# A change to a kernel

A Trainium2 kernel in raw Bass. Each change is traced through the code before it is run; then its result is given, and at the end why.

## The inputs

The reference program's inputs, by name, type and shape:

~~~text
x: float32 [3327, 256]
adj: float32 [3327, 3327]
L0_gnn_W1: float32 [256, 64]
L0_gnn_W2: float32 [64, 64]
L0_gnn_W3: float32 [256, 64]
L0_gnn_U1: float32 [2, 256, 256]
L0_gnn_U2: float32 [2, 256, 256]
L0_gnn_U3: float32 [2, 256, 256]
L0_gnn_gamma: float32 [256]
L0_gnn_beta: float32 [256]
L2_gnn_W: float32 [256]
L3_gnn_weight: float32 [256, 256]
L3_gnn_bias: float32 [256]
~~~

## The kernel

This version passes the check below. Parts that the changes do not touch are left out, as marked.

~~~python
from contextlib import ExitStack
import concourse.bass as bass
from concourse import mybir
F32, F16, I32 = mybir.dt.float32, mybir.dt.float16, mybir.dt.int32
ALU = mybir.AluOpType
ACT = mybir.ActivationFunctionType
AX = mybir.AxisListType
P = 128
N = 3327
T = (N + P - 1) // P
NP = T * P
D = 256
DK = 64
HALF = T // 2
CH = HALF * P
LC = 512
NLC = (NP + LC - 1) // LC
STEPS = 2
LN_EPS = 1e-5
P_NUC = 0.9
SCALE_A = 256.0
SCALE_P = 4096.0
SCALE_U = 64.0
T_LOW, T_HIGH = 2.5e-5, 1.1
HALVINGS = (3, 5)
AHEAD = (14.0, 30.0)
T_START = (1e-3, 2.5e-4)
SEG = (13, 26)
SORTED = (24, 72)
EXACT = 42
HALF_ULP = 1.001 * 2.0 ** -24
SLACK = 1.002
BIG = 1e5
def graph_kernel(nc, x, adj_t, adj_n, W1, W2, W3, U1, U2, U3, gamma, beta, wl2, wl3, bias, out):
    ctx = ExitStack()
    with ctx:
        def sb(name, shape, dt=F32):
            return ctx.enter_context(nc.sbuf_tensor(name, shape, dt))
        def sem(name):
            return ctx.enter_context(nc.semaphore(name))
        def dram(name, shape, dt):
            return nc.dram_tensor(name, shape, dt, kind="Internal").ap()
# ... lines 43 to 46 left out
        da_h = dram("da_h", [T, P, 2, CH], F16)
        da_l = dram("da_l", [T, P, 2, CH], F16)
        m0h = sb("m0h", [P, T, D + 2], F16)
        m0l = sb("m0l", [P, T, D], F16)
        wide = sb("wide", [P, 4 * T * D // 2])
        fbh = wide[:, 0:T * D].bitcast(F16).rearrange("p (t c) -> p t c", t=T)
        fbl = wide[:, T * D:2 * T * D].bitcast(F16).rearrange("p (t c) -> p t c", t=T)
        xr = wide[:, 0:T * D].rearrange("p (t c) -> p t c", t=T)
        yr = wide[:, T * D:2 * T * D].rearrange("p (t c) -> p t c", t=T)
        csum = xr[:, :, D // 2:D]
        m1 = wide[:, T * D:2 * T * D].bitcast(F16).rearrange("p (s t c) -> p s t c", s=2, t=T)
        q_s = sb("q_s", [P, NP], F16)
        k_h = sb("k_h", [P, NP], F16)
        k_l = sb("k_l", [P, NP], F16)
        e = sb("e", [P, NP])
        xt_h = e[:, :].bitcast(F16).rearrange("p (d n) -> p d n", d=2)
        pb = sb("pb", [P, 2, NP], F16)
        xt_l = pb
        win = pb[:, :, :].rearrange("p s n -> p (s n)").bitcast(F32)
        mask = pb[:, 0, :].rearrange("p (b c) -> p b c", b=2)
        pt = sb("pt", [P, 2, T, P], F16)
        a32 = sb("a32", [P, 2, CH])
        a_h = sb("a_h", [P, 2, CH], F16)
        a_l = sb("a_l", [P, 2, CH], F16)
        dump = sb("dump", [P, NP], F16)
        u_h = sb("u_h", [P, 12, D], F16)
        u_l = sb("u_l", [P, 12, D], F16)
        ut = sb("ut", [P, 3, 2, 4, P], F16)
        r6h = sb("r6h", [P, 6 * D], F16)
        r6l = sb("r6l", [P, 6 * D], F16)
        r2h, r2l = r6h[:, 3 * D:6 * D], r6l[:, 3 * D:6 * D]
# ... lines 78 to 120 left out
        def psum(name, cols=LC):
            return ctx.enter_context(nc.psum_tensor(name, [P, cols], F32))
# ... lines 123 to 130 left out
        consts_made = sem("consts_made")
        wq_hi, wq_split, u_hi, u_lo = sem("wq_hi"), sem("wq_split"), sem("u_hi"), sem("u_lo")
        var_ready, std_ready = sem("var_ready"), sem("std_ready")
        relu_ready, m0_hi, m0_lo = sem("relu_ready"), sem("m0_hi"), sem("m0_lo")
        h_out = sem("h_out")
        m0_in = sem("m0_in")
        xt_ready, xt_hi, xt_lo = sem("xt_ready"), sem("xt_hi"), sem("xt_lo")
        tp_ready, tp_taken = sem("tp_ready"), sem("tp_taken")
        pt_made = sem("pt_made")
        prj_ready, prj_taken = sem("prj_ready"), sem("prj_taken")
        logit_ready, logit_taken = sem("logit_ready"), sem("logit_taken")
        negmax_ready, exp_done = sem("negmax_ready"), sem("exp_done")
        flag_ready, flags_summed = sem("flag_ready"), sem("flags_summed")
        kept_ready, ph_done, pl_done = sem("kept_ready"), sem("ph_done"), sem("pl_done")
        attn_ready, attn_taken = sem("attn_ready"), sem("attn_taken")
        a_in = [sem("a_in0"), sem("a_in1")]
        a_out = [sem("a_out0"), sem("a_out1")]
        halves_in = [sem("halves_in0"), sem("halves_in1")]
        hi_done, lo_done, col_done = sem("hi_done"), sem("lo_done"), sem("col_done")
        chunk_used = sem("chunk_used")
        s_taken = sem("s_taken")
        fb_made = sem("fb_made")
        xa_out = sem("xa_out")
        h_in, y_made, y_out = sem("h_in"), sem("y_made"), sem("y_out")
        r6_in, z_ready = sem("r6_in"), sem("z_ready")
        cnt_taken, root_ready = sem("cnt_taken"), sem("root_ready")
        op_made = sem("op_made")
        g_ready, g_made = sem("g_ready"), sem("g_made")
        row_made, row_out = sem("row_made"), sem("row_out")
        def wait(eng, s, v):
            if not (isinstance(v, int) and v <= 0):
                eng.wait_ge(s, v)
        def dma_wait(sp, s, v):
            wait(sp, s, v)
            if not isinstance(v, int):
                sp.sem_inc(sp_steps, 1)
        def chunk(pass_no, i, b):
            return 2 * T * pass_no + 2 * i + b
        def split_no(pass_no, i, b):
            return chunk(pass_no - (1 if pass_no > 1 else 0), i, b)
        PG = (2 * T + 7) // 8
        UG = 3
        def group(s, i, g, operands=False):
            if s == 0:
                return PG * i + g
            return PG * T + (PG + UG) * i + (PG if operands else 0) + g
        LAST_GROUP = PG * T + (PG + UG) * T
        def rows(d, i):
            return d[bass.ts(i, P), :]
        def tiles(d):
            return d.rearrange("(t p) c -> p t c", p=P)
        wst = e[:, 0:5 * P]
        w3_s = dump[:, 0:4 * D].bitcast(F32).rearrange("p (d c) -> p d c", d=2)
        ust = pt[:, :, :, :].rearrange("p s t c -> p (s t c)").bitcast(F32)[:, 0:12 * D]
        block = ctx.enter_context(nc.Block())
        @block.sync
        def _(sp):
            def load_a(pass_no, i, b):
                g = split_no(pass_no, i, b)
                src = adj_n if pass_no == 4 else adj_t
                dma_wait(sp, hi_done, g - 1)
                dma_wait(sp, lo_done, g - 1)
                if pass_no == 0:
                    dma_wait(sp, col_done, g - 1)
                elif pass_no == 2 and isinstance(i, int) and i == 0:
                    dma_wait(sp, col_done, 2 * T)
                sp.dma_start(a32[:, b, :], src[i, :, b, :]).then_inc(a_in[b], 16)
            sp.dma_start(xr, tiles(x)).then_inc(x_in, 16)
            w5 = wst.rearrange("p (a c) -> p a c", a=5)
            for dup in range(2):
                half = slice(dup * DK, (dup + 1) * DK)
                sp.dma_start(w5[:, 0:2, half], W1.rearrange("(d p) c -> p d c", p=P)).then_inc(w_in, 16)
                sp.dma_start(w5[:, 2:4, half], W3.rearrange("(d p) c -> p d c", p=P)).then_inc(w_in, 16)
                sp.dma_start(w5[0:DK, 4, half], W2).then_inc(w_in, 16)
                sp.dma_start(w5[DK:P, 4, half], W2).then_inc(w_in, 16)
            for dst, src in ((gam, gamma), (bet, beta), (w2r, wl2), (bia, bias)):
                sp.dma_start(dst[:, :], src.partition_broadcast(P)).then_inc(w_in, 16)
            sp.dma_start(w3_s[:, :, :], wl3.rearrange("(d p) c -> p d c", p=P)).then_inc(w_in, 16)
            for s in range(STEPS):
                for n, U in enumerate((U1, U2, U3)):
                    first = (3 * s + n) * 2 * D
                    sp.dma_start(ust[:, first:first + 2 * D].rearrange("p (d c) -> p d c", d=2),
                                 U[s].rearrange("(d p) c -> p d c", p=P)).then_inc(u_in, 16)
            for b in range(2):
                load_a(0, 0, b)
            dma_wait(sp, m0_lo, 1)
            sp.dma_start(tiles(d_h), xr).then_inc(h_out, 16)
# ... lines 218 to 220 left out
            def halves_out(i):
                for b in range(2):
                    dma_wait(sp, hi_done, chunk(0, i, b) + 1)
                    dma_wait(sp, lo_done, chunk(0, i, b) + 1)
                    sp.dma_start(da_h[i, :, b, :], a_h[:, b, :]).then_inc(a_out[b], 16)
                    sp.dma_start(da_l[i, :, b, :], a_l[:, b, :]).then_inc(a_out[b], 16)
            def load_halves(i):
                for b in range(2):
                    dma_wait(sp, chunk_used, chunk(1, i, b) - 1)
                    sp.dma_start(a_h[:, b, :], da_h[i, :, b, :]).then_inc(halves_in[b], 16)
                    sp.dma_start(a_l[:, b, :], da_l[i, :, b, :]).then_inc(halves_in[b], 16)
            def attention_rows_out(i):
                dma_wait(sp, attn_taken, i + 1)
                sp.dma_start(rows(dx_h, i), r2h[:, 2 * D:3 * D]).then_inc(xa_out, 16)
                sp.dma_start(rows(dx_l, i), r2l[:, 2 * D:3 * D]).then_inc(xa_out, 16)
            def next_chunks(s, i):
                last = isinstance(i, int) and i == T - 1
                for b in range(2):
                    load_a(s + 1 if last else s, 0 if last else i + 1, b)
            def step0(i):
                if not (isinstance(i, int) and i == T - 1):
                    next_chunks(0, i)
                halves_out(i)
                if not (isinstance(i, int) and i == 0):
                    attention_rows_out(i - 1)
            step0(0)
            step0(1)
            with sp.Fori(2, T - 1) as i:
                step0(i)
            step0(T - 1)
# ... lines 251 to 258 left out
            def hidden_in(i):
                dma_wait(sp, y_made, i)
                sp.dma_start(stage[:, 0, 0:D], rows(d_h, i)).then_inc(h_in, 16)
            def operands_before(i):
                dma_wait(sp, z_ready, i)
                sp.dma_start(r6h[:, 0:2 * D], fbh[:, i, :]).then_inc(r6_in, 16)
                sp.dma_start(r6l[:, 0:2 * D], fbl[:, i, :]).then_inc(r6_in, 16)
                sp.dma_start(r6h[:, 2 * D:3 * D], m0h[:, i, 0:D]).then_inc(r6_in, 16)
                sp.dma_start(r6l[:, 2 * D:3 * D], m0l[:, i, :]).then_inc(r6_in, 16)
            def y_rows_out(i):
                dma_wait(sp, y_made, i + 1)
                sp.dma_start(rows(d_y, i), stage[:, 1, 0:D]).then_inc(y_out, 16)
            def step1(i):
                first, last = (isinstance(i, int) and i == n for n in (0, T - 1))
                if first:
                    dma_wait(sp, fb_made, 1)
                    dma_wait(sp, m0_in, 32)
                else:
                    hidden_in(i - 1)
                if last:
                    for b in range(2):
                        load_a(2, 0, b)
                else:
                    load_halves(i + 1)
                operands_before(i)
                if not first:
                    y_rows_out(i - 1)
            step1(0)
            step1(1)
            with sp.Fori(2, T - 1) as i:
                step1(i)
            step1(T - 1)
            hidden_in(T - 1)
            y_rows_out(T - 1)
            dma_wait(sp, y_out, 16 * T)
            sp.dma_start(xr, tiles(x)).then_inc(x_in, 16)
            sp.dma_start(yr, tiles(d_y)).then_inc(x_in, 16)
            def result_out(i):
                dma_wait(sp, row_made, i + 1)
                sp.dma_start(rows(out, i), xr[:, i, :]).then_inc(row_out, 16)
            for pass_no in (2, 3, 4):
                def layer(i, pass_no=pass_no):
                    if not (pass_no == 4 and isinstance(i, int) and i == T - 1):
                        next_chunks(pass_no, i)
                    if not (isinstance(i, int) and i == 0):
                        if pass_no == 4:
                            result_out(i - 1)
                layer(0)
                layer(1)
                with sp.Fori(2, T - 1) as i:
                    layer(i)
                layer(T - 1)
            result_out(T - 1)
            dma_wait(sp, row_out, 16 * T)
        @block.gpsimd
        def _(pool):
            pool.memset(ident[:, :], 0.0)
            pool.memset(unit[:, :], 0.0)
            pool.memset(m0h[:, :, D:D + 2], 1.0)
            pool.memset(flag[:, :], 0.0)
            pool.memset(all_ones[:, :], 1.0)
            pool.memset(pen[:, :], 0.0)
            pool.memset(eps[:, :], LN_EPS)
            pool.drain()
            pool.affine_select(out=unit[:, :], in_=unit[:, :], compare_op=ALU.not_equal, fill=1.0,
                               base=0, pattern=[[-1, P]], channel_multiplier=1)
            pool.affine_select(out=ident[:, :], in_=ident[:, :], compare_op=ALU.not_equal, fill=SCALE_A,
                               base=0, pattern=[[-1, P]], channel_multiplier=1).then_inc(consts_made, 1)
            pool.wait_ge(h_out, 48)
            pool.memset(csum, 0.0)
            pool.drain()
            with pool.Fori(0, T) as i:
                for b in range(2):
                    half = slice(b * HALF, (b + 1) * HALF)
                    pool.wait_ge(a_in[b], 16 * (i + 1))
                    pool.tensor_tensor(csum[:, half, :], csum[:, half, :],
                                       a32[:, b, :].rearrange("p (t c) -> p t c", t=HALF),
                                       ALU.add).then_inc(col_done, 1)
        @block.scalar
        def _(act):
            def split_hi(pass_no, i, b):
                act.wait_ge(a_in[b], 16 * (T * (pass_no - (1 if pass_no > 1 else 0)) + i + 1))
                if pass_no == 0:
                    wait(act, a_out[b], 32 * i)
                wait(act, chunk_used, chunk(pass_no, i, b) - 1)
                act.activation(a_h[:, b, :], a32[:, b, :], ACT.Copy, scale=SCALE_A).then_inc(hi_done, 1)
            def roots(n):
                act.wait_ge(var_ready, n)
                act.activation(rstd[:, :], mean[:, :, 1], ACT.Sqrt, bias=eps[:, 0:1]).then_inc(std_ready, 1)
            def operand_hi(n, src):
                act.wait_ge(relu_ready, n)
                act.activation(m0h[:, :, 0:D], src, ACT.Copy).then_inc(m0_hi, 1)
            act.wait_ge(w_in, 16 * 13)
            act.activation(wq_h[:, :, :].rearrange("p a c -> p (a c)"), wst, ACT.Copy, scale=SCALE_U)
            act.activation(w3_h[:, :, :], w3_s[:, :, :], ACT.Copy, scale=SCALE_U).then_inc(wq_hi, 1)
            act.wait_ge(consts_made, 1)
            roots(1)
            operand_hi(1, xr)
            act.wait_ge(u_in, 16 * 6)
            act.activation(u_h[:, :, :].rearrange("p a c -> p (a c)"), ust, ACT.Copy, scale=SCALE_U).then_inc(u_hi, 1)
            def take_group(n, dst, width=8 * P):
                act.wait_ge(tp_ready, n[0] + 1)
                act.activation(dst, tp[n[1] % 2][:, 0:width], ACT.Copy).then_inc(tp_taken, 1)
            def take_weights(s, i):
                wait(act, attn_ready, s * T + i)
                flat = pt[:, :, :, :].rearrange("p s t c -> p (s t c)")
                for g in range(PG):
                    w = min(8 * P, 2 * NP - g * 8 * P)
                    take_group((group(s, i, g), g), flat[:, g * 8 * P:g * 8 * P + w], w)
                act.drain().then_inc(pt_made, 1)
            def take_operands(i):
                wait(act, z_ready, i)
                for g in range(UG):
                    take_group((group(1, i, g, True), g), ut[:, g, :, :, :].rearrange("p s b c -> p (s b c)"))
            def take_xt(s):
                if s == 0:
                    act.wait_ge(wq_split, 1)
                with act.Fori(0, HALF) as j:
                    for b in range(2):
                        t = 2 * j + b
                        act.wait_ge(xt_ready, T * s + t + 1)
                        act.activation(xt_h[:, :, bass.ts(t, P)],
                                       accs[b][:, 0:2 * P].rearrange("p (d c) -> p d c", d=2),
                                       ACT.Copy).then_inc(xt_hi, 1)
            for s in range(STEPS):
                take_xt(s)
                if s == 0:
                    act.wait_ge(u_lo, 1)
                def scores(i, s=s):
                    if s == 0:
                        for b in range(2):
                            split_hi(s, i, b)
                    act.wait_ge(negmax_ready, s * T + i + 1)
                    for b in range(2):
                        cols = slice(b * CH, min((b + 1) * CH, N))
                        act.activation(e[:, cols], e[:, cols], ACT.Exp, bias=col["negmax"],
                                       accum_out=zm[:, 0, b:b + 1]).then_inc(exp_done, 1)
                    if not (isinstance(i, int) and i == 0):
                        take_weights(s, i - 1)
                        if s == 1:
                            take_operands(i - 1)
                    for b in range(2):
                        cols = slice(b * CH, (b + 1) * CH)
                        act.wait_ge(kept_ready, 2 * (s * T + i) + b + 1)
                        act.activation(pb[:, 0, cols], e[:, cols], ACT.Copy, scale=SCALE_P).then_inc(ph_done, 1)
                scores(0)
                scores(1)
                with act.Fori(2, T) as i:
                    scores(i)
                take_weights(s, T - 1)
                if s == 1:
                    take_operands(T - 1)
            for b in range(2):
                split_hi(2, 0, b)
            roots(2)
            roots(3)
            operand_hi(2, yr)
            act.wait_ge(var_ready, 4)
            act.activation(dis[:, :], rcs[:, :], ACT.Sqrt).then_inc(std_ready, 1)
            for pass_no in (2, 3, 4):
                def root(i, pass_no=pass_no):
                    if pass_no == 2:
                        act.wait_ge(cnt_taken, i + 1)
                        act.activation(col["cnt"], stage[:, 1, D:D + 1], ACT.Sqrt).then_inc(root_ready, 1)
                    if pass_no < 4:
                        act.wait_ge(var_ready, 4 + T * (pass_no - 2) + i + 1)
                        act.activation(rstd[:, 0:1], mean[:, 0, 1:2], ACT.Sqrt, bias=eps[:, 0:1]).then_inc(std_ready, 1)
                def take_hidden(i):
                    wait(act, g_ready, i)
                    take_group((LAST_GROUP + i, 0), ut[:, 0, 0, :, :].rearrange("p b c -> p (b c)"), 4 * P)
                def layer(i, pass_no=pass_no):
                    split_hi(pass_no, i, 0)
                    if pass_no == 3 and not (isinstance(i, int) and i < 2):
                        take_hidden(i - 2)
                    split_hi(pass_no, i, 1)
                    root(i - 1)
                layer(1)
                layer(2)
                with act.Fori(3, T) as i:
                    layer(i)
                if pass_no == 3:
                    take_hidden(T - 2)
                if pass_no < 4:
                    split_hi(pass_no + 1, 0, 0)
                root(T - 1)
                if pass_no == 3:
                    take_hidden(T - 1)
                if pass_no < 4:
                    split_hi(pass_no + 1, 0, 1)
        @block.vector
        def _(v):
            def ts(*a, **k):
                return v.tensor_scalar(*a, **k)
            def split_lo(pass_no, i, b):
                g = split_no(pass_no, i, b)
                v.wait_ge(hi_done, g + 1)
                v.scalar_tensor_tensor(a_l[:, b, :], a32[:, b, :], SCALE_A, a_h[:, b, :],
                                       ALU.mult, ALU.subtract).then_inc(lo_done, 1)
            def batched_stats(src, n):
                stats = cand[:, 0:6 * T].rearrange("p (t k) -> p t k", t=T)
                with v.Fori(0, T) as t:
                    v.bn_stats(stats[:, t, :], src[:, t, :])
                v.drain()
                apart, within = srt[:, 0:T], ex[:, 0:T]
                v.tensor_tensor(mean[:, :, 0], stats[:, :, 1], stats[:, :, 4], ALU.add)
                v.tensor_tensor(apart, stats[:, :, 1], stats[:, :, 4], ALU.subtract)
                v.tensor_tensor(within, stats[:, :, 2], stats[:, :, 5], ALU.add)
                v.drain()
                ts(mean[:, :, 0], mean[:, :, 0], 0.5, None, ALU.mult)
                v.scalar_tensor_tensor(apart, apart, 0.25, apart, ALU.mult, ALU.mult)
                v.drain()
                v.scalar_tensor_tensor(mean[:, :, 1], within, 1 / D, apart, ALU.mult, ALU.add)
                v.drain().then_inc(var_ready, 1)
                v.wait_ge(std_ready, n)
                v.reciprocal(rstd[:, :], rstd[:, :])
                v.drain()
            def apply(dst, src):
                with v.Fori(0, T) as t:
                    ts(dst[:, t, :], src[:, t, :], mean[:, t, 0:1], rstd[:, bass.ds(t, 1)], ALU.subtract, ALU.mult)
                v.drain()
            v.wait_ge(wq_hi, 1)
# ... lines 480 to 492 left out
            def projections(s):
                qh, ql = dump[0:DK, 0:LC], dump[0:DK, LC:2 * LC]
                if s == 1:
                    v.wait_ge(pt_made, T)
                with v.Fori(0, HALF) as j:
                    for b in range(2):
                        t = 2 * j + b
# ... lines 500 to 521 left out
            def take_logits(s, i):
                v.drain()
                for c in range(NLC):
                    w = min(LC, N - c * LC)
                    v.wait_ge(logit_ready, NLC * (s * T + i) + c + 1)
                    ts(e[:, c * LC:c * LC + w], lg[c % 3][:, 0:w], 1.0, None, ALU.mult, ALU.max,
                       accum_out=cmx[:, c:c + 1]).then_inc(logit_taken, 1)
                v.drain()
                v.reduce_max(col["negmax"], cmx[:, 0:NLC], AX.X)
                v.drain()
                ts(col["negmax"], col["negmax"], -1.0, None, ALU.mult).then_inc(negmax_ready, 1)
            def mass_above(t, dst):
                v.scalar_tensor_tensor(dump[:, 0:N], e[:, 0:N], t, e[:, 0:N], ALU.is_gt, ALU.mult, accum_out=dst)
                v.drain()
            def compare():
                ts(gg[:, 0:1], mass, col["c"], None, ALU.is_ge)
                ts(gg[:, 1:2], mass, col["c"], None, ALU.is_lt)
            def narrow():
                v.tensor_tensor(t2[:, :], gg[:, :], mf[:, :], ALU.mult)
                v.scalar_tensor_tensor(t3[:, :], gg[:, :], BIG, mf[:, :], ALU.mult, ALU.add)
                v.drain()
                v.tensor_tensor(lf[:, :], lf[:, :], t2[:, :], ALU.max)
                v.tensor_tensor(hf[:, :], hf[:, :], t3[:, :], ALU.min)
            def interpolate(ahead):
                v.drain()
                v.scalar_tensor_tensor(col["w"], lf[:, 0:1], -ahead, col["c"], ALU.mult, ALU.add)
                v.tensor_tensor(col["wf"], hf[:, 1:2], lf[:, 1:2], ALU.subtract)
                v.tensor_tensor(col["wd"], lf[:, 0:1], hf[:, 0:1], ALU.subtract)
# ... lines 550 to 559 left out
            def exact_path():
                v.memset(lf[:, 0:1], T_LOW)
                v.drain()
                with v.Fori(0, EXACT):
                    v.tensor_tensor(mid, lf[:, 0:1], hf[:, 0:1], ALU.add)
                    v.drain()
# ... lines 566 to 587 left out
            def drop_surplus():
                ts(dump[:, :], e[:, :], col["t"], 2.0, ALU.is_equal, ALU.mult)
                ts(col["inv"], col["t"], HALF_ULP, None, ALU.mult)
                ts(col["q1"], col["m"], -2.0, None, ALU.mult)
                v.drain()
                v.tensor_tensor(col["inv"], col["inv"], col["t"], ALU.add)
                v.drain()
                v.tensor_tensor_scan(win[:, 0:NP], dump[:, :], col["inv"].broadcast_to([P, NP]), col["q1"],
                                     ALU.add, ALU.min)
                v.drain()
                v.scalar_tensor_tensor(dump[:, :], win[:, 0:NP], col["t"], e[:, :], ALU.max, ALU.is_le)
                v.drain()
            def find_threshold(s, i, midway=lambda: None):
# ... lines 601 to 603 left out
                K = HALVINGS[s] + 2
# ... lines 605 to 690 left out
                if s == 0:
# ... lines 692 to 697 left out
                    for b in range(2):
# ... lines 699 to 701 left out
                        v.drain().then_inc(kept_ready, 1)
                else:
                    with v.If(worst > 8191):
                        exact_path()
                    drop_surplus()
# ... lines 707 to 711 left out
            def weights_lo(s, i):
                for b in range(2):
                    cols = slice(b * CH, (b + 1) * CH)
                    v.wait_ge(ph_done, 2 * (s * T + i) + b + 1)
                    v.scalar_tensor_tensor(pb[:, 1, cols], e[:, cols], SCALE_P, pb[:, 0, cols],
                                           ALU.mult, ALU.subtract).then_inc(pl_done, 1)
            def take_s(s, i):
                v.drain()
                v.wait_ge(chunk_used, chunk(s, i, 1) + 1)
                acc = accs[0]
                if s == 0:
                    one = bass.ds(i, 1)
                    ts(col["deg"], acc[:, D:D + 1], SCALE_A * 1e-12, None, ALU.max)
                    v.drain()
                    v.reciprocal(rrs[:, one], col["deg"])
# ... lines 727 to 729 left out
                    v.scalar_tensor_tensor(fbl[:, i, 0:D], acc[:, 0:D], rrs[:, one], fbh[:, i, 0:D],
                                           ALU.mult, ALU.subtract).then_inc(s_taken, 1)
                else:
                    one = bass.ds(i, 1)
                    wait(v, z_ready, i)
# ... lines 735 to 741 left out
            def norm_factor():
                v.drain()
                v.tensor_tensor(col["Zk"], zk[:, 0:1], zk[:, 1:2], ALU.add)
                v.drain()
                ts(col["rz"], col["Zk"], SCALE_P, None, ALU.mult)
                v.drain()
                v.reciprocal(col["rz"], col["rz"])
                v.drain()
            def take_attention(s, i):
                v.wait_ge(attn_ready, s * T + i + 1)
                if s == 0:
                    wait(v, xa_out, 32 * i)
                ts(r2h[:, 2 * D:3 * D], acc_p[:, 0:D], col["rz"], None, ALU.mult)
                v.drain()
                v.scalar_tensor_tensor(r2l[:, 2 * D:3 * D], acc_p[:, 0:D], col["rz"], r2h[:, 2 * D:3 * D],
                                       ALU.mult, ALU.subtract).then_inc(attn_taken, 1)
                v.drain()
            def take_z(i):
                v.drain()
                v.wait_ge(z_ready, i + 1)
                v.wait_ge(h_in, 16 * (i + 1))
                wait(v, y_out, 16 * i)
                v.scalar_tensor_tensor(stage[:, 1, 0:D], acc_z[:, 0:D], 1 / SCALE_U, stage[:, 0, 0:D],
                                       ALU.mult, ALU.add).then_inc(y_made, 1)
            for s in range(STEPS):
                if s == 1:
# ... lines 768 to 771 left out
                    v.drain()
                    ts(rcs[:, :], rcs[:, :], SCALE_A, None, ALU.mult)
                    v.drain()
                    v.reciprocal(rcs[:, :], rcs[:, :])
# ... lines 776 to 779 left out
                    v.drain()
                    with v.Fori(0, T) as i:
                        one = bass.ds(i, 1)
                        v.tensor_tensor(stage[:, 0, 0:D], fbh[:, i, 0:D], fbl[:, i, 0:D], ALU.add)
# ... lines 784 to 793 left out
                def head(i, s=s):
                    take_logits(s, i)
                    if s == 0:
                        for b in range(2):
                            split_lo(s, i, b)
                    v.drain()
                head(0)
# ... lines 801 to 805 left out
                def tile(i, s=s):
                    head(i)
                    if s == 1:
                        if not (isinstance(i, int) and i == 1):
                            take_z(i - 2)
                        take_s(s, i - 1)
                    find_threshold(s, i, lambda: take_attention(s, i - 1))
                    norm_factor()
                    weights_lo(s, i)
                    if s == 0:
                        take_s(s, i)
                tile(1)
                if s == 1:
                    tile(2)
                with v.Fori(3 if s == 1 else 2, T) as i:
                    tile(i)
                if s == 1:
                    take_z(T - 2)
                    take_s(s, T - 1)
                take_attention(s, T - 1)
                if s == 1:
                    take_z(T - 1)
            def chunk_lo(pass_no, i, b):
                if pass_no == 2:
                    v.wait_ge(hi_done, split_no(pass_no, i, b) + 1)
                    ts(mask[:, b, :], a32[:, b, :], 0.0, None, ALU.is_gt)
                split_lo(pass_no, i, b)
            for b in range(2):
                chunk_lo(2, 0, b)
            v.wait_ge(x_in, 48)
            batched_stats(yr, 2)
            apply(yr, yr)
            v.tensor_tensor(yr, yr, gam[:, None, :].broadcast_to([P, T, D]), ALU.mult)
            v.drain()
            v.tensor_tensor(yr, yr, bet[:, None, :].broadcast_to([P, T, D]), ALU.add)
            v.drain()
            v.tensor_tensor(xr, xr, yr, ALU.add)
            v.drain()
            batched_stats(xr, 3)
            apply(yr, xr)
            flat = wide[:, T * D:2 * T * D]
            ts(flat, flat, 0.0, None, ALU.max).then_inc(relu_ready, 1)
# ... lines 848 to 851 left out
            for pass_no in (2, 3, 4):
                def take(i, pass_no=pass_no):
                    v.drain()
                    v.wait_ge(chunk_used, chunk(pass_no, i, 1) + 1)
                    if pass_no == 2:
                        v.tensor_copy(stage[:, 1, 0:D + 1], accs[1][:, 0:D + 1])
                        v.tensor_copy(stage[:, 0, 0:D + 1], accs[0][:, 0:D + 1]).then_inc(s_taken, 1)
                        v.drain().then_inc(cnt_taken, 1)
                    elif pass_no == 3:
                        v.scalar_tensor_tensor(xr[:, i, :], accs[0][:, 0:D], 1 / SCALE_A, xr[:, i, :],
                                               ALU.mult, ALU.add).then_inc(s_taken, 1)
                    else:
                        ts(stage[:, 0, 0:D], accs[0][:, 0:D], dis[:, bass.ds(i, 1)], 1 / SCALE_A, ALU.mult,
                           ALU.mult).then_inc(s_taken, 1)
                    v.drain()
                def finish(i, pass_no=pass_no):
                    v.drain()
                    if pass_no == 4:
                        v.tensor_tensor(xr[:, i, :], xr[:, i, :], bia[:, :], ALU.add)
                        v.drain()
                        v.tensor_tensor(xr[:, i, :], xr[:, i, :], stage[:, 0, 0:D], ALU.add).then_inc(row_made, 1)
                        return
                    if pass_no == 2:
                        v.wait_ge(root_ready, i + 1)
                        ts(col["cnt"], col["cnt"], 1e-12, None, ALU.max)
                        v.drain()
                        v.reciprocal(col["inv"], col["cnt"])
                        v.drain()
                        ts(col["inv"], col["inv"], SCALE_A, None, ALU.mult)
                        v.drain()
                        v.scalar_tensor_tensor(stage[:, 0, 0:D + 1], stage[:, 1, 0:D + 1], col["inv"],
                                               stage[:, 0, 0:D + 1], ALU.mult, ALU.add)
                        v.drain()
                        v.reciprocal(col["deg"], stage[:, 0, D:D + 1])
                        v.drain()
                        v.scalar_tensor_tensor(xr[:, i, :], stage[:, 0, 0:D], col["deg"], xr[:, i, :],
                                               ALU.mult, ALU.add)
                        v.drain()
                    v.bn_stats(bst[:, 0:6], xr[:, i, :])
                    v.drain()
                    v.bn_aggr(mean[:, 0, :], bst[:, 0:6])
                    v.drain().then_inc(var_ready, 1)
                    v.wait_ge(std_ready, 4 + T * (pass_no - 2) + i + 1)
                    v.reciprocal(col["inv"], rstd[:, 0:1])
                    v.drain()
                    ts(stage[:, 1, 0:D], xr[:, i, :], mean[:, 0, 0:1], col["inv"], ALU.subtract, ALU.mult)
                    v.drain()
                    if pass_no == 2:
                        v.scalar_tensor_tensor(stage[:, 1, 0:D], stage[:, 1, 0:D], 0.0, w2r[:, :],
                                               ALU.max, ALU.mult)
                        v.drain()
                        v.tensor_copy(m1[:, 0, i, :], stage[:, 1, 0:D])
                        v.drain()
                        v.tensor_tensor(m1[:, 1, i, :], stage[:, 1, 0:D], m1[:, 0, i, :],
                                        ALU.subtract).then_inc(op_made, 1)
                    else:
                        wait(v, tp_ready, LAST_GROUP + i)
                        ts(r2h[:, 0:D], stage[:, 1, 0:D], 0.0, None, ALU.max)
                        v.drain()
                        v.scalar_tensor_tensor(r2l[:, 0:D], stage[:, 1, 0:D], 0.0, r2h[:, 0:D],
                                               ALU.max, ALU.subtract).then_inc(op_made, 1)
                def weighted(i):
                    v.drain()
                    v.wait_ge(g_ready, i + 1)
                    ts(stage[:, 1, 0:D], acc_x[:, 0:D], dis[:, bass.ds(i, 1)], 1 / SCALE_U, ALU.mult, ALU.mult)
                    v.drain()
                    v.tensor_copy(m0h[:, i, 0:D], stage[:, 1, 0:D])
                    v.drain()
                    v.tensor_tensor(m0l[:, i, :], stage[:, 1, 0:D], m0h[:, i, 0:D], ALU.subtract)
                    v.drain().then_inc(g_made, 1)
                def layer(i, pass_no=pass_no):
                    chunk_lo(pass_no, i, 0)
                    take(i - 1)
                    chunk_lo(pass_no, i, 1)
                    if pass_no == 3 and not (isinstance(i, int) and i < 2):
                        weighted(i - 2)
                    finish(i - 1)
                layer(1)
                with v.Fori(2, T) as i:
                    layer(i)
                take(T - 1)
                if pass_no == 3:
                    weighted(T - 2)
                if pass_no < 4:
                    chunk_lo(pass_no + 1, 0, 0)
                finish(T - 1)
                if pass_no == 3:
                    weighted(T - 1)
                if pass_no < 4:
                    chunk_lo(pass_no + 1, 0, 1)
        @block.tensor
        def _(pe):
            mm = pe.matmul
            def three(out, wh, wl, mh, ml, start, stop):
                mm(out, wh, mh, start=start, stop=False)
                mm(out, wh, ml, start=False, stop=False)
                return mm(out, wl, mh, start=False, stop=stop)
            def projections(s):
                if s == 0:
                    pe.wait_ge(m0_lo, 1)
                else:
                    pe.wait_ge(m0_in, 32)
                def transposed(t, b):
                    wait(pe, xt_hi, T * s + t - 1)
                    wait(pe, xt_lo, T * s + t - 1)
                    for bank, src in ((accs[b], m0h), (lg[b], m0l)):
                        for d in range(2):
                            last = mm(bank[:, d * P:(d + 1) * P], src[:, t, d * P:(d + 1) * P], unit[:, :],
                                      start=True, stop=True)
                    last.then_inc(xt_ready, 1)
                transposed(0, 0)
                transposed(1, 1)
                with pe.Fori(1, HALF) as j:
                    for b in range(2):
                        transposed(2 * j + b, b)
                pe.wait_ge(xt_hi, T * (s + 1))
                pe.wait_ge(xt_lo, T * (s + 1))
                for c in range(NLC):
# ... lines 970 to 982 left out
                    three(acc_p[:, 0:w], wq_h[0:DK, 4, :], wq_l[0:DK, 4, :], dump[0:DK, 0:w],
                          dump[0:DK, LC:LC + w], True, True).then_inc(prj_ready, 1)
            def logits(s, i):
                for c in range(NLC):
                    w = min(LC, N - c * LC)
                    n = NLC * (s * T + i) + c
                    if c < 3:
                        wait(pe, logit_taken, NLC * (s * T + i))
                    else:
                        pe.wait_ge(logit_taken, n - 2)
                    mm(lg[c % 3][:, 0:w], q_s[:, bass.ts(i, P)], k_h[:, c * LC:c * LC + w], start=True, stop=False)
                    mm(lg[c % 3][:, 0:w], q_s[:, bass.ts(i, P)], k_l[:, c * LC:c * LC + w], start=False,
                       stop=True).then_inc(logit_ready, 1)
            def start_group(n, place):
                wait(pe, tp_taken, n - (1 if place > 0 else 0))
            def attention(s, i):
                pe.wait_ge(ph_done, 2 * (s * T + i + 1))
                pe.wait_ge(pl_done, 2 * (s * T + i + 1))
                for g in range(PG):
                    start_group(group(s, i, g), g)
# ... lines 1003 to 1012 left out
            def sum_flags(s, i):
                pe.wait_ge(flag_ready, s * T + i + 1)
                mm(acc_p[:, 0:2], all_ones[:, :], flag[:, :], start=True, stop=True).then_inc(flags_summed, 1)
            def adjacency(pass_no, i):
                wait(pe, s_taken, T * pass_no + i)
                acc = accs[0]
                if pass_no == 0:
                    mm(acc[:, 0:D + 1], ident[:, :], m0h[:, i, 0:D + 1], start=True, stop=False)
                    mm(acc[:, 0:D], ident[:, :], m0l[:, i, :], start=False, stop=False)
                if pass_no == 1:
                    mm(acc[:, :], ident[:, :], fbh[:, i, :], start=True, stop=False)
                    mm(acc[:, :], ident[:, :], fbl[:, i, :], start=False, stop=False)
                for b in range(2):
                    g = chunk(pass_no, i, b)
                    if pass_no == 1:
                        pe.wait_ge(halves_in[b], 32 * (i + 1))
                    else:
                        pe.wait_ge(hi_done, split_no(pass_no, i, b) + 1)
                        pe.wait_ge(lo_done, split_no(pass_no, i, b) + 1)
                    for k in range(HALF):
                        kt = b * HALF + k
                        wh, wl = a_h[:, b, k * P:(k + 1) * P], a_l[:, b, k * P:(k + 1) * P]
                        width = (D + 1, 2 * D, D + 1, D, D)[pass_no]
                        mh, ml = {
# ... lines 1037 to 1041 left out
                        }[pass_no]
                        narrow = width if pass_no == 1 else D
                        final = kt == T - 1
                        mm(acc[:, 0:width], wh, mh, start=(pass_no > 1 and kt == 0), stop=False)
                        mm(acc[:, 0:narrow], wh, ml, start=False, stop=False)
                        last = mm(acc[:, 0:width], wl, mh, start=False, stop=final)
                        if pass_no == 2:
                            wm = mask[:, b, k * P:(k + 1) * P]
                            mm(accs[1][:, 0:width], wm, mh, start=(kt == 0), stop=False)
                            last = mm(accs[1][:, 0:D], wm, ml, start=False, stop=final)
                    last.then_inc(chunk_used, 1)
            def u_products(i):
                pe.wait_ge(r6_in, 64 * (i + 1))
                pe.wait_ge(attn_taken, T + i + 1)
                for g in range(UG):
                    start_group(group(1, i, g, True), g)
                    for n, src in enumerate((r6h, r6l)):
                        for j in range(4):
                            last = pe.transpose(tp[g % 2][:, (4 * n + j) * P:(4 * n + j + 1) * P],
                                                src[:, (4 * g + j) * P:(4 * g + j + 1) * P], unit[:, :])
                    last.then_inc(tp_ready, 1)
                pe.wait_ge(tp_taken, group(1, i, UG, True))
                wait(pe, y_made, i)
                for d in range(12):
# ... lines 1066 to 1081 left out
                def tile(i, s=s):
                    logits(s, i)
                    attention(s, i - 1)
                    adjacency(s, i)
                    sum_flags(s, i)
                    if s == 1:
                        u_products(i - 1)
# ... lines 1089 to 1127 left out
_INS = ["x", "adj_t", "adj_n", "W1", "W2", "W3", "U1", "U2", "U3", "gamma", "beta", "wl2", "wl3", "bias"]
def kernel(**inputs):
# ... lines 1130 to 1148 left out
    args = [nc.dram_tensor(n, arrays[n].shape, F32, kind="ExternalInput").ap() for n in _INS]
    out = nc.dram_tensor("out", (NP, D), F32, kind="ExternalOutput").ap()
# ... lines 1151 to 1154 left out
~~~

## The check

Each version is built for the chip and then run in the instruction-level simulator with its race detector on. The run must end, and the outputs must be finite and agree with the reference within bounds. A version can fail by a data race, a semaphore race, a deadlock, NaN or inf, wrong values, a read of memory that it has not written, or a refusal by the build. The simulator fills memory that was never written with NaN and refuses most reads of bytes that still belong to an earlier tile.

## Change 1, to the kernel above

~~~diff
--- before.py
+++ after.py
@@ -59,6 +59,7 @@
         k_h = sb("k_h", [P, NP], F16)
         k_l = sb("k_l", [P, NP], F16)
         e = sb("e", [P, NP])
+        e2 = e[:, :].rearrange("p (b c) -> p b c", b=2)
         xt_h = e[:, :].bitcast(F16).rearrange("p (d n) -> p d n", d=2)
         pb = sb("pb", [P, 2, NP], F16)
         xt_l = pb
@@ -143,7 +144,7 @@
         flag_ready, flags_summed = sem("flag_ready"), sem("flags_summed")
         kept_ready, ph_done, pl_done = sem("kept_ready"), sem("ph_done"), sem("pl_done")
         attn_ready, attn_taken = sem("attn_ready"), sem("attn_taken")
-        a_in = [sem("a_in0"), sem("a_in1")]
+        a_in = [[sem(f"a_in{k}{b}") for b in range(2)] for k in range(2)]
         a_out = [sem("a_out0"), sem("a_out1")]
         halves_in = [sem("halves_in0"), sem("halves_in1")]
         hi_done, lo_done, col_done = sem("hi_done"), sem("lo_done"), sem("col_done")
@@ -175,6 +176,12 @@
                 return PG * i + g
             return PG * T + (PG + UG) * i + (PG if operands else 0) + g
         LAST_GROUP = PG * T + (PG + UG) * T
+        def loaded(pass_no, i, b, pair=None):
+            if pass_no == 0:
+                return a32[:, b, :], a_in[0][b], 16 * (i + 1)
+            odd, j = pair or (i % 2, i // 2)
+            loads = HALF * (pass_no - 2) + j + 1 + (0 if odd else T)
+            return (e2 if odd else a32)[:, b, :], a_in[odd][b], 16 * loads
         def rows(d, i):
             return d[bass.ts(i, P), :]
         def tiles(d):
@@ -185,16 +192,18 @@
         block = ctx.enter_context(nc.Block())
         @block.sync
         def _(sp):
-            def load_a(pass_no, i, b):
+            def load_a(pass_no, i, b, pair=None):
                 g = split_no(pass_no, i, b)
                 src = adj_n if pass_no == 4 else adj_t
-                dma_wait(sp, hi_done, g - 1)
-                dma_wait(sp, lo_done, g - 1)
+                ahead = 2 if pass_no < 2 or (pass_no == 2 and isinstance(i, int) and i == 0) else 4
+                dma_wait(sp, hi_done, g + 1 - ahead)
+                dma_wait(sp, lo_done, g + 1 - ahead)
                 if pass_no == 0:
                     dma_wait(sp, col_done, g - 1)
                 elif pass_no == 2 and isinstance(i, int) and i == 0:
                     dma_wait(sp, col_done, 2 * T)
-                sp.dma_start(a32[:, b, :], src[i, :, b, :]).then_inc(a_in[b], 16)
+                buffer, arrived, _ = loaded(pass_no, i, b, pair)
+                sp.dma_start(buffer, src[i, :, b, :]).then_inc(arrived, 16)
             sp.dma_start(xr, tiles(x)).then_inc(x_in, 16)
             w5 = wst.rearrange("p (a c) -> p a c", a=5)
             for dup in range(2):
@@ -290,6 +299,10 @@
             step1(T - 1)
             hidden_in(T - 1)
             y_rows_out(T - 1)
+            dma_wait(sp, ph_done, 4 * T)
+            dma_wait(sp, pl_done, 4 * T)
+            for b in range(2):
+                load_a(2, 1, b)
             dma_wait(sp, y_out, 16 * T)
             sp.dma_start(xr, tiles(x)).then_inc(x_in, 16)
             sp.dma_start(yr, tiles(d_y)).then_inc(x_in, 16)
@@ -297,16 +310,20 @@
                 dma_wait(sp, row_made, i + 1)
                 sp.dma_start(rows(out, i), xr[:, i, :]).then_inc(row_out, 16)
             for pass_no in (2, 3, 4):
-                def layer(i, pass_no=pass_no):
-                    if not (pass_no == 4 and isinstance(i, int) and i == T - 1):
-                        next_chunks(pass_no, i)
+                def layer(i, pair=None, pass_no=pass_no):
+                    beyond = isinstance(i, int) and i > T - 3
+                    if not (pass_no == 4 and beyond):
+                        for b in range(2):
+                            load_a(pass_no + 1 if beyond else pass_no, i + 2 - T if beyond else i + 2, b, pair)
                     if not (isinstance(i, int) and i == 0):
                         if pass_no == 4:
                             result_out(i - 1)
                 layer(0)
                 layer(1)
-                with sp.Fori(2, T - 1) as i:
-                    layer(i)
+                with sp.Fori(1, HALF - 1) as j:
+                    layer(2 * j, (0, j))
+                    layer(2 * j + 1, (1, j))
+                layer(T - 2)
                 layer(T - 1)
             result_out(T - 1)
             dma_wait(sp, row_out, 16 * T)
@@ -330,18 +347,19 @@
             with pool.Fori(0, T) as i:
                 for b in range(2):
                     half = slice(b * HALF, (b + 1) * HALF)
-                    pool.wait_ge(a_in[b], 16 * (i + 1))
+                    pool.wait_ge(a_in[0][b], 16 * (i + 1))
                     pool.tensor_tensor(csum[:, half, :], csum[:, half, :],
                                        a32[:, b, :].rearrange("p (t c) -> p t c", t=HALF),
                                        ALU.add).then_inc(col_done, 1)
         @block.scalar
         def _(act):
-            def split_hi(pass_no, i, b):
-                act.wait_ge(a_in[b], 16 * (T * (pass_no - (1 if pass_no > 1 else 0)) + i + 1))
+            def split_hi(pass_no, i, b, pair=None):
+                buffer, arrived, count = loaded(pass_no, i, b, pair)
+                act.wait_ge(arrived, count)
                 if pass_no == 0:
                     wait(act, a_out[b], 32 * i)
                 wait(act, chunk_used, chunk(pass_no, i, b) - 1)
-                act.activation(a_h[:, b, :], a32[:, b, :], ACT.Copy, scale=SCALE_A).then_inc(hi_done, 1)
+                act.activation(a_h[:, b, :], buffer, ACT.Copy, scale=SCALE_A).then_inc(hi_done, 1)
             def roots(n):
                 act.wait_ge(var_ready, n)
                 act.activation(rstd[:, :], mean[:, :, 1], ACT.Sqrt, bias=eps[:, 0:1]).then_inc(std_ready, 1)
@@ -426,16 +444,18 @@
                 def take_hidden(i):
                     wait(act, g_ready, i)
                     take_group((LAST_GROUP + i, 0), ut[:, 0, 0, :, :].rearrange("p b c -> p (b c)"), 4 * P)
-                def layer(i, pass_no=pass_no):
-                    split_hi(pass_no, i, 0)
+                def layer(i, pair=None, pass_no=pass_no):
+                    split_hi(pass_no, i, 0, pair)
                     if pass_no == 3 and not (isinstance(i, int) and i < 2):
                         take_hidden(i - 2)
-                    split_hi(pass_no, i, 1)
+                    split_hi(pass_no, i, 1, pair)
                     root(i - 1)
                 layer(1)
                 layer(2)
-                with act.Fori(3, T) as i:
-                    layer(i)
+                layer(3)
+                with act.Fori(2, HALF) as j:
+                    layer(2 * j, (0, j))
+                    layer(2 * j + 1, (1, j))
                 if pass_no == 3:
                     take_hidden(T - 2)
                 if pass_no < 4:
@@ -449,10 +469,10 @@
         def _(v):
             def ts(*a, **k):
                 return v.tensor_scalar(*a, **k)
-            def split_lo(pass_no, i, b):
+            def split_lo(pass_no, i, b, pair=None):
                 g = split_no(pass_no, i, b)
                 v.wait_ge(hi_done, g + 1)
-                v.scalar_tensor_tensor(a_l[:, b, :], a32[:, b, :], SCALE_A, a_h[:, b, :],
+                v.scalar_tensor_tensor(a_l[:, b, :], loaded(pass_no, i, b, pair)[0], SCALE_A, a_h[:, b, :],
                                        ALU.mult, ALU.subtract).then_inc(lo_done, 1)
             def batched_stats(src, n):
                 stats = cand[:, 0:6 * T].rearrange("p (t k) -> p t k", t=T)
@@ -825,11 +845,11 @@
                 take_attention(s, T - 1)
                 if s == 1:
                     take_z(T - 1)
-            def chunk_lo(pass_no, i, b):
+            def chunk_lo(pass_no, i, b, pair=None):
                 if pass_no == 2:
                     v.wait_ge(hi_done, split_no(pass_no, i, b) + 1)
-                    ts(mask[:, b, :], a32[:, b, :], 0.0, None, ALU.is_gt)
-                split_lo(pass_no, i, b)
+                    ts(mask[:, b, :], loaded(pass_no, i, b, pair)[0], 0.0, None, ALU.is_gt)
+                split_lo(pass_no, i, b, pair)
             for b in range(2):
                 chunk_lo(2, 0, b)
             v.wait_ge(x_in, 48)
@@ -919,16 +939,17 @@
                     v.drain()
                     v.tensor_tensor(m0l[:, i, :], stage[:, 1, 0:D], m0h[:, i, 0:D], ALU.subtract)
                     v.drain().then_inc(g_made, 1)
-                def layer(i, pass_no=pass_no):
-                    chunk_lo(pass_no, i, 0)
+                def layer(i, pair=None, pass_no=pass_no):
+                    chunk_lo(pass_no, i, 0, pair)
                     take(i - 1)
-                    chunk_lo(pass_no, i, 1)
+                    chunk_lo(pass_no, i, 1, pair)
                     if pass_no == 3 and not (isinstance(i, int) and i < 2):
                         weighted(i - 2)
                     finish(i - 1)
                 layer(1)
-                with v.Fori(2, T) as i:
-                    layer(i)
+                with v.Fori(1, HALF) as j:
+                    layer(2 * j, (0, j))
+                    layer(2 * j + 1, (1, j))
                 take(T - 1)
                 if pass_no == 3:
                     weighted(T - 2)
~~~

### Trace

1. Hunks in order.
- `e2 = e[:, :].rearrange("p (b c) -> p b c", b=2)`: a view over `e`, no new bytes.
- `a_in` becomes four semaphores, `a_in[k][b]`.
- `loaded(...)` returns buffer, semaphore and target count: `a32` for pass 0 and even tiles, `e2` for odd tiles of passes 2 to 4.
- `load_a` gets `pair` and `ahead` (2 or 4), and writes `buffer`.
- SP after `y_rows_out(T - 1)`: waits on `ph_done` and `pl_done` at 4T, then loads tile 1 of pass 2.
- SP `layer` loads tile i+2, unrolled by two, with the last two tiles peeled.
- Pool waits on `a_in[0][b]`.
- ACT `split_hi` takes `pair`; its loop is peeled through `layer(3)` and unrolled by two.
- DVE `split_lo`, `chunk_lo` and `layer` likewise.

2. Shapes. T = (3327+127)//128 = 26, HALF = 13, CH = 1664, NP = 3328. `e` is [128, 3328] fp32, so `e2` is [128, 2, 1664] fp32, the shape of `a32`. Each `src[i, :, b, :]` fits `e2[:, b, :]`. The operand is fp32 SBUF read by ACT and DVE, exactly as `a32` was. SBUF does not grow. Two more semaphores are added; the Trainium skill's overview gives 256 per core, and the printed list is far below that.

3. Tile coverage.
- SP per pass: `layer(0)` loads tile 2 and `layer(1)` tile 3. `Fori(1, 12)` gives j = 1..11: at j=1 layers 2 and 3 load tiles 4 and 5; at j=6 layers 12 and 13 load 14 and 15; at j=11 layers 22 and 23 load 24 and 25. `layer(24)` has `i > 23`, so it loads tile 24+2-26 = 0 of the next pass, and `layer(25)` loads tile 1. In pass 4 both skip. Pass 2 has tile 0 from `step1(T - 1)` and tile 1 from the new lines.
- ACT: tile 0 beforehand, then 1, 2, 3, then j = 2..12 gives 4..25.
- DVE: tile 0, then 1, then j = 1..12 gives 2..25.
Every tile is loaded once and split once by each engine.

4. Can parity and `pair` disagree? `layer(2 * j, (0, j))` on SP loads 2j+2, even, so `odd` = 0 is right; `(1, j)` loads 2j+3, odd. SP discards the count, so passing j rather than j+1 is harmless. The tuple `(0, j)` is non-empty and hence truthy, so `pair or ...` never reaches `i % 2` with a loop value. In pass 0, where i is a loop value with no pair, `loaded` returns early. T is even, so alternation carries across passes: tile 25 is in `e2`, and the next tile 0 is in `a32`.

5. Counts on arrival.
- Even, pass 2: tile 0 gives 13*0+0+1+26 = 27 loads; 26 came in pass 0, so this is the 27th. Tile 2 gives 28.
- Even, pass 3, tile 0: 13+0+1+26 = 40 = 26+13+1. Pass 4, tile 24: 26+12+1+26 = 65 = 26+39.
- Odd: pass 2 tile 1 gives 1; tile 3 (`layer(3)`, `pair` None, j=1) gives 2; pass 3 tile 1 gives 14; pass 4 tile 25 gives 39.
All equal the actual number of DMAs on that semaphore, times 16.

6. Is a buffer overwritten too early? For ahead = 4 the waits are `hi_done >= g-3` and `lo_done >= g-3`. Pass 2 tile 2, b=0: g = 56, wait 53, so chunks 0..52 are done; chunk 52 is tile 0, b=0, the previous owner of `a32[:, 0, :]`. With b=1 the wait is 54 and chunk 53 is done. Middle: tile 14, b=1, g = 81, wait 78, covers chunk 77, tile 12, b=1. Boundary: pass 3 tile 0, b=0, g = 104, wait 101, covers chunk 100 = pass 2 tile 24. ACT and DVE emit their chunks in chunk order, and the Trainium skill's PSUM page calls those queues strict FIFO. The `mask` read of the buffer comes before `split_lo` on DVE, so `lo_done` covers it.
For pass 2 tile 0, ahead = 2: g = 52, wait 51, covers chunk 50, the tile 25 half 0 of pass 0; `col_done >= 52` covers the Pool reader.

7. Can two DMAs share a semaphore in flight? The Trainium skill's DMA page warns that this lets a wait pass early. On `a_in[k][b]`, the load of tile i+2 is issued only after `hi_done` for chunk (i, b), and `split_hi` had waited for that arrival in full. So one is in flight per semaphore. At the first odd load the semaphore is unused. Closed by `act.wait_ge(arrived, count)` ahead of the `hi_done` increment.

8. Is `e` free when tile 1 of pass 2 is loaded into it? Users of `e`: `take_logits` writes on DVE, `ACT.Exp` in place, threshold code on DVE, `pb[:, 0, cols]` Copy on ACT (`ph_done`), and `weights_lo` on DVE (`pl_done`). Each step gives 2 per tile, 2*26*2 = 104 = 4T, so the wait at 4T is the final increment of both. `tile` calls `find_threshold` before `weights_lo`, so its readers precede `pl_done` in DVE order, with drains. `xt_h`, a view of `e`, feeds PE projections, which precede the logits that DVE puts into `e`; `wst` is older still. Parts of `find_threshold` and `projections` are left out; nothing printed touches `e` after `weights_lo` of tile 25.
Do later phases use it? `batched_stats` uses `cand`, `srt` and `ex`; passes 2 to 4 use `xr`, `yr`, `stage`, `m1`, `mask` (in `pb`), `ut` and `r2h`. No printed line uses `e`. Some declarations and four lines before the pass loop are left out.

9. Could the new SP wait deadlock? It follows `y_rows_out(T - 1)`, which waits `y_made` 26; that comes from `take_z(25)`, after `weights_lo` of tile 25. So `ph_done` and `pl_done` already reach 104, and `hi_done >= 52` was met by pass 0. The x and y loads follow directly. ACT reaches `split_hi(2, 1, 0)` only after `operand_hi(2, yr)`, which needs those loads; SP has nothing ahead of them that needs tile 1.

10. Could the steady loop deadlock? SP `layer(i)` waits for both splits of tile i, then in pass 4 for `row_made >= i`. DVE does `chunk_lo(i, 0)`, `take(i-1)`, `chunk_lo(i, 1)`, `finish(i-1)`: the splits of i precede row i-1. Tile i+1 is already in the other buffer. At `layer(25)` of pass 3, SP waits for tile 25 and then loads (4, 1); tile 0 of pass 4 was issued at `layer(24)`. ACT splits of the next pass wait for `chunk_used` of chunk g-2, from the unchanged PE order. No cycle.

11. Peeled and unrolled bodies. ACT `layer(3)` in pass 3 calls `take_hidden(1)`, as trip i=3 did; j=2 gives `take_hidden(2)` and `(3)`, and `root(3)`, `root(4)`. DVE j=1 calls `weighted(0)` for i=2 and `weighted(1)` for i=3. Indices such as `2 * j - 1` are affine, as `t = 2 * j + b` already is in `take_xt`. SP `src` in pass 4 is `adj_n`, also for the early loads at pass 3 layers 24 and 25.

12. Weighing. No fault appears. The riskiest new access is the DMA of pass 2 tile 1 into `e2`; `dma_wait(sp, pl_done, 4 * T)` with `dma_wait(sp, ph_done, 4 * T)` closes it. What remains is a use of `e` in an unprinted line, or the builder's register room for the doubled loop bodies. The forecast is a pass.

Verdict before the run: it passes the check (chance of passing: 86 in 100).

### Result

The version passed the check.

## Why change 1 passed

A near version failed with a semaphore race:

~~~text
SemaphoreRace: Activation (I-1024) waits for semaphore $135 a_in0 >= 464, which can be met by SP (I-348) (incremented it to 464) and also by SP (I-354) (incremented it to 480): on hardware the wait may pass after either.
~~~

From that version to this one (the hunks that bear on the fault; 10 others are left out):

~~~diff
--- before.py
+++ after.py
@@ -145,5 +145,5 @@
         kept_ready, ph_done, pl_done = sem("kept_ready"), sem("ph_done"), sem("pl_done")
         attn_ready, attn_taken = sem("attn_ready"), sem("attn_taken")
-        a_in = [sem("a_in0"), sem("a_in1")]
+        a_in = [[sem(f"a_in{k}{b}") for b in range(2)] for k in range(2)]
         a_out = [sem("a_out0"), sem("a_out1")]
         halves_in = [sem("halves_in0"), sem("halves_in1")]
@@ -177,8 +177,10 @@
             return PG * T + (PG + UG) * i + (PG if operands else 0) + g
         LAST_GROUP = PG * T + (PG + UG) * T
-        def loaded(pass_no, i, b, odd=None):
-            if pass_no > 1 and (i % 2 if odd is None else odd):
-                return e2[:, b, :]
-            return a32[:, b, :]
+        def loaded(pass_no, i, b, pair=None):
+            if pass_no == 0:
+                return a32[:, b, :], a_in[0][b], 16 * (i + 1)
+            odd, j = pair or (i % 2, i // 2)
+            loads = HALF * (pass_no - 2) + j + 1 + (0 if odd else T)
+            return (e2 if odd else a32)[:, b, :], a_in[odd][b], 16 * loads
         def rows(d, i):
             return d[bass.ts(i, P), :]
@@ -201,5 +203,6 @@
                 elif pass_no == 2 and isinstance(i, int) and i == 0:
                     dma_wait(sp, col_done, 2 * T)
-                sp.dma_start(loaded(pass_no, i, b, odd), src[i, :, b, :]).then_inc(a_in[b], 16)
+                buffer, arrived, _ = loaded(pass_no, i, b, pair)
+                sp.dma_start(buffer, src[i, :, b, :]).then_inc(arrived, 16)
             sp.dma_start(xr, tiles(x)).then_inc(x_in, 16)
             w5 = wst.rearrange("p (a c) -> p a c", a=5)
@@ -351,10 +354,11 @@
         @block.scalar
         def _(act):
-            def split_hi(pass_no, i, b, odd=None):
-                act.wait_ge(a_in[b], 16 * (T * (pass_no - (1 if pass_no > 1 else 0)) + i + 1))
+            def split_hi(pass_no, i, b, pair=None):
+                buffer, arrived, count = loaded(pass_no, i, b, pair)
+                act.wait_ge(arrived, count)
                 if pass_no == 0:
                     wait(act, a_out[b], 32 * i)
                 wait(act, chunk_used, chunk(pass_no, i, b) - 1)
-                act.activation(a_h[:, b, :], loaded(pass_no, i, b, odd), ACT.Copy, scale=SCALE_A).then_inc(hi_done, 1)
+                act.activation(a_h[:, b, :], buffer, ACT.Copy, scale=SCALE_A).then_inc(hi_done, 1)
             def roots(n):
                 act.wait_ge(var_ready, n)
~~~

The change keeps two tile loads in flight, and the easiest place to break is the arrival count. A load for tile i+2 waits only for `hi_done` and `lo_done` of tile i, so nothing orders it after ACT's wait for tile i+1.

In the near version both parities incremented the same `a_in[b]`. ACT's `a_in0 >= 464` is 16·(26+2+1), the wait for pass 2, tile 2. SP's increment to 464 is that tile's load, and the one to 480 is likely tile 3's. Tile 3, half 0, is chunk 58: its load waits for counts of 55, so chunk 54 (tile 1) is finished, but not chunk 56 (tile 2). Either increment could meet the wait.

`a_in = [[sem(f"a_in{k}{b}") for b in range(2)] for k in range(2)]` separates the parities, and `return (e2 if odd else a32)[:, b, :], a_in[odd][b], 16 * loads` gives each its own count. The next load on one semaphore is then two tiles later, issued after the split that already waited for the former.

The message reports the hazard, and the Trainium skill's DMA page gives the rule: one semaphore per in-flight slot, since a later DMA's partial increments can fill an earlier count. The kernel before the change shared `a_in[b]` safely because its load waited for the preceding tile's chunk in that half.

On a chip. No chip run of this version is shown, and a pass in the simulator leaves that open.

The trace in hindsight. The forecast was right. Step 7 decided it: it asked whether two DMAs share a semaphore in flight and closed that with the split's own wait, the very fault of the near version. Recounted: tile 2 of pass 2 is load 28 on its even semaphore, pass 4 tile 24 is load 65, pass 4 tile 25 is load 39 on the odd one, and chunk 56 waits for 53. Step 8 rested partly on left-out lines of `find_threshold`, `projections` and some declarations; the pass settles in the simulator its doubt about another use of `e`, and the doubt about register room for the doubled bodies.

To carry over. When a change deepens DMA prefetch from one tile to two and each tile's load is waited for by its own count, check that each buffer in flight has its own arrival semaphore, with counts recomputed per buffer, and that the next load on it waits for the consumer of the last one.
